# A change to a kernel

A Trainium2 kernel in raw Bass. Each change is traced through the code before it is run; then its result is given, and at the end why.

## The inputs

From the reference program:

~~~python
kernel_name = 'mk_macaron_d2_jaxref_r8_4db2c9'
~~~

The reference program's inputs, by name, type and shape:

~~~text
L0_attn_hidden_states: float32 [2, 1024, 512]
L0_attn_qkv_w: float32 [12288, 512]
L0_attn_out_w: float32 [512, 4096]
L0_attn_gate_w: float32 [4096, 512]
L0_attn_norm_w: float32 [4096]
L0_ffn_W_base: float32 [512, 512]
L0_ffn_b_base: float32 [512]
L0_ffn_W_gate: float32 [8, 512]
L0_ffn_A: float32 [8, 16, 512]
L0_ffn_B: float32 [8, 512, 16]
L1_attn_wq: float32 [512, 512]
L1_attn_bq: float32 [512]
L1_attn_wk: float32 [512, 128]
L1_attn_bk: float32 [128]
L1_attn_wv: float32 [512, 128]
L1_attn_bv: float32 [128]
L1_ffn_Wq: float32 [64, 512]
L1_ffn_Wr: float32 [48, 64]
L1_ffn_aux_keys: float32 [128, 64]
L1_ffn_aux_values: float32 [128, 512]
L1_ffn_Wvd: float32 [32, 512]
L1_ffn_Wvu: float32 [512, 32]
L1_ffn_Wu1: float32 [128, 512]
L1_ffn_bu1: float32 [128]
L1_ffn_Wu2: float32 [1, 128]
L1_ffn_bu2: float32 [1]
L1_ffn_gate_w1: float32 []
L1_ffn_gate_bias: float32 []
L1_ffn_log_rel: float32 [128]
~~~

## The kernel

This version passes the check below. Parts that the changes do not touch are left out, as marked.

~~~python
from contextlib import ExitStack
import numpy as np
import concourse.bass as bass
from concourse import mybir
# ... lines 5 to 10 stand in the diff
P = 128
D = 512
KC = D // P
NT = 16
T = NT * P
B = 2
# ... lines 17 to 22 stand in the diff
GT = T // G
CH = GT // P
BOT, RDIM, NSLOT, VB = 64, 48, 128, 32
H, KV, HD = 32, 8, 16
REP = H // KV
QK = H + KV
NSPLIT = 6
KS = NSPLIT * HD
HALF = P // 2
VW = 32
SENTINEL, TAKEN, TAKEN_LINE = -3.0e38, -3.3e38, -3.2e38
LOW = -1.0e30
GELU_SCALE = float(np.sqrt(2.0 / np.pi))
def fixed_below(value, n):
    return type(value) is int and value < n
class Chain:
    def __init__(self, eng, sem):
        self.eng, self.sem, self.n, self.base = eng, sem, 0, 0
    def beside(self, ins):
        self.n += 1
        ins.then_inc(self.sem, 1)
    def __call__(self, ins):
        self.n += 1
        ins.then_inc(self.sem, 1)
        self.eng.wait_ge(self.sem, self.base + self.n)
def apart(eng, sem):
    eng.sem_inc(sem, 1)
def looped(chains, eng, start, stop, steps, body):
    (chain,) = chains if chains else (None,)
    with eng.Fori(start, stop) as i:
# ... lines 53 to 61 left out
def program(nc, a, out):
    ctx = ExitStack()
    with ctx:
        def sb(name, shape, dt=F32, where=ctx):
            return where.enter_context(nc.sbuf_tensor(name, shape, dt))
        sems = {}
        def sem(name):
            if name not in sems:
                sems[name] = ctx.enter_context(nc.semaphore(name))
            return sems[name]
        psum = ctx.enter_context(nc.psum_tensor("psum", [P, 8, 512], F32))
        bank = [psum[:, i, :] for i in range(8)]
# ... lines 74 to 76 left out
        ones = sb("ones", [P, P])
# ... lines 78 to 88 left out
        x_dram = nc.dram_tensor("x_kept", [NT, P, D], F32, kind="Internal").ap()
# ... lines 90 to 142 left out
        rope = sb("rope", [P, TB, 2, HD], where=actx)
        qkb = sb("qkb", [P, 2, QK, HD], where=actx)
        rot = sb("rot", [P, 2, QK, HD], where=actx)
        rg = sb("rg", [P, 2, 2, 384], where=actx)
        pr = sb("pr", [P, 2, 2, NSLOT], where=actx)
        prt = sb("prt", [P, 2, 2, NSLOT], where=actx)
        gc = sb("gc", [P, 2, 2, P], where=actx)
        gt = sb("gt", [P, 2, 2, P], where=actx)
        gg = sb("gg", [P, 2, P], where=actx)
        actx.close()
        rec = sb("rec", [P, 4, 2, 2], where=tctx)
        qs = sb("qs", [P, 2, TB, 2, KS], BF16, where=tctx)
        ks = sb("ks", [P, TB, KS], BF16, where=tctx)
        qst = sb("qst", [P, 4, 2, TB * P], BF16, where=tctx)
        kst = sb("kst", [P, 2, TB * P], BF16, where=tctx)
        qup = sb("qup", [P, 2, 2, TB * P], BF16, where=tctx)
        kup = sb("kup", [P, 2, TB * P // 2], BF16, where=tctx)
        vst = sb("vst", [P, 2, TB, VW], where=tctx)
        pp = sb("pp", [P, 8, 512], where=tctx)
        m1 = sb("m1", [P, 2, TB], where=tctx)
        nm = sb("nm", [P, 2, 2 * TB], BF16, where=tctx)
        nmt = sb("nmt", [4 * TB, P], BF16, where=tctx)
        pvs = xb[:, 1, :]
        qr = xb[:, 0, 0:2 * TB * HD].rearrange("p (t j d) -> p t j d", t=TB, j=2)
        kr = xn[:, 0, 0:TB * HD].rearrange("p (t d) -> p t d", t=TB)
        osb = sb("osb", [P, 512], where=tctx)
        oo = sb("oo", [P, 2, 4, 2, HD], where=tctx)
        tctx.close()
        lctx = ExitStack()
        l_xn = sb("l_xn", [P, 2, D], where=lctx)
# ... lines 173 to 184 stand in the diff
        dt_tab = sb("dt_tab", [P, 2, P], where=lctx)
        kdec = sb("kdec", [P, LH], where=lctx)
        bdec = sb("bdec", [P, LH], where=lctx)
        nwh = sb("nwh", [P, LH], where=lctx)
        qT = sb("qT", [P, 2, GT], where=lctx)
        kvt = sb("kvt", [P, 2, CH, 2, P], where=lctx)
        kT = sb("kT", [P, GT], where=lctx)
        gate = sb("gate", [P, GT], where=lctx)
        qd = sb("qd", [P, GT], where=lctx)
        ktok = sb("ktok", [P, GT], where=lctx)
        sc = sb("sc", [P, GT], where=lctx)
        kvs = sb("kvs", [P, CH, P], where=lctx)
        at = sb("at", [P, GT], where=lctx)
        at2 = sb("at2", [P, GT], where=lctx)
        y1 = sb("y1", [P, GT], where=lctx)
        y_hi = sb("y_hi", [P, GT], F32R, where=lctx)
        y_lo = sb("y_lo", [P, GT], F32R, where=lctx)
        rnorm = sb("rnorm", [P, NT], where=lctx)
        lctx.close()
        PHASES = ["ffn_a", "lin", "ffn_b", "mem_a", "att", "mem_b"]
        phase_done = {p: sem(f"{p}_done") for p in PHASES}
        x_loaded, consts_loaded = sem("x_loaded"), sem("consts_loaded")
        pe_steps, act_steps = sem("pe_steps"), sem("act_steps")
        dve_steps, pool_steps = sem("dve_steps"), sem("pool_steps")
        RAISED = {}
        for what in ("bn", "xn", "xt", "xhi", "xlo"):
            RAISED[what] = {p: NT for p in PHASES}
        for what in ("ve", "sd", "norm"):
            RAISED[what] = {p: 1 for p in PHASES}
        RAISED["used"] = {"ffn_a": NT // 2, "ffn_b": NT // 2, "mem_a": NT // 2, "att": NT, "mem_b": NT // 2}
# ... lines 215 to 228 left out
        def enter(eng, phase):
            if before(phase) is not None:
# ... lines 231 to 242 left out
        def stats_dve(dve, chain, phase):
# ... lines 244 to 246 left out
            chain(dve.tensor_tensor(d[:, :], stats[:, :, 1], stats[:, :, 4], ALU.subtract))
# ... lines 248 to 252 left out
            chain(dve.reciprocal(rstd[:, :], rstd[:, :]))
# ... lines 254 to 262 left out
        def norm_dve(dve, phase, t, s, first, buf=None):
            buf = xn if buf is None else buf
            if not first:
                dve.wait_ge(sem("xt"), past(phase, "xt") + t - 1)
            dve.tensor_scalar(buf[:, s, :], x[:, t, :], rstd[:, bass.ds(t, 1)], nmr[:, bass.ds(t, 1)],
                              ALU.mult, ALU.add).then_inc(sem("xn"), 1)
        def norm_act(act, t, s):
            act.activation(xn[:, s, :], x[:, t, :], ACT.Identity, scale=rstd[:, bass.ds(t, 1)],
                           bias=nmr[:, bass.ds(t, 1)]).then_inc(sem("xn"), 1)
# ... lines 272 to 275 left out
        def transpose_pe(pe, phase, t, s, first, ps, buf=None):
            buf = xn if buf is None else buf
# ... lines 278 to 283 left out
        def hi_act(act, phase, t, s, used, ps, xh=None):
            xh = xt_hi if xh is None else xh
            act.wait_ge(sem("xt"), past(phase, "xt") + t + 1)
            if used is not None:
                act.wait_ge(sem("used"), past(phase, "used") + used)
            act.activation(xh[:, s, :, :], ps[:, :].rearrange("p (k n) -> p k n", k=KC), ACT.Copy)\
               .then_inc(sem("xhi"), 1)
        def lo_dve(dve, phase, t, s, ps, xh=None, xl=None):
            xh, xl = (xt_hi, xt_lo) if xh is None else (xh, xl)
            dve.wait_ge(sem("xhi"), past(phase, "xhi") + t + 1)
            dve.tensor_tensor(xl[:, s, :, :], ps[:, :].rearrange("p (k n) -> p k n", k=KC),
                              xh[:, s, :, :].bitcast(F32), ALU.subtract).then_inc(sem("xlo"), 1)
        def product_pe(pe, ps, s, hi, lo, c0, c1_, xh=None, xl=None, stop=True):
            xh, xl = (xt_hi, xt_lo) if xh is None else (xh, xl)
# ... lines 298 to 304 left out
        def exists(n, limit):
            return type(n) is not int or 0 <= n < limit
# ... lines 307 to 373 left out
        def ffn_act(act, phase):
            def pair(q, r):
# ... lines 376 to 379 left out
                if exists(q, NP):
# ... lines 381 to 385 left out
                    act.activation(hwt[:, :, :], FFN_H[:, 0:2 * P].rearrange("p (s n) -> p s n", s=2), ACT.Copy)\
# ... lines 387 to 395 left out
        def ffn_dve(dve, chain, phase):
            def route(q, r):
# ... lines 398 to 400 left out
                apart(dve, sem("apart_dve"))
                chain.beside(dve.max(top[:, 0, :], lg[:, 0, 0:8]))
                chain(dve.max(top[:, 1, :], lg[:, 1, 0:8]))
                dve.tensor_tensor(lgm[:, :, :], lg[:, :, 0:8], top[:, :, 0:1].to_broadcast([P, 2, 8]), ALU.subtract)\
                   .then_inc(sem("lg"), 1)
                chain(dve.tensor_copy(rep[:, :, 0:2], top[:, :, 0:2]))
                apart(dve, sem("apart_dve"))
# ... lines 408 to 413 left out
                chain(dve.tensor_reduce(rsum[:, 0, :], rw[:, :, :], AX, ALU.add))
                chain(dve.reciprocal(rsum[:, 1, :], rsum[:, 0, :]))
# ... lines 416 to 439 left out
                    los_dve(dve, phase, q + 1, 1 - r)
                if exists(q, NP):
                    route(q, r)
                if exists(q - 1, NP):
                    next_stats(q - 1)
            pairs(dve, chain, 2 * 11, pair)
            dve.wait_ge(sem("x"), past(phase, "x") + NT)
            dve.sem_inc(phase_done[phase], 1)
        QQ, KK, VV, GG = range(4)
        PJ = bank[0]
        PKV = [bank[1], bank[2]]
        TS, KVP, ATP = bank[3], bank[4], bank[5]
        OUTP = [bank[6], bank[7]]
        SLOTS = LH * G
        KINDS = ["q", "k", "v", "g", "o"]
        FIRST_TILES = [0, 1, 2, 3]
        TILES_IN = {(0, QQ): [4], (0, KK): [5], (0, VV): [6, 7],
                    (1, QQ): [8, 9], (1, KK): [10, 11, 12], (1, VV): [13, 14, 15]}
        def tiles_in(k, kind):
            return TILES_IN.get((k, kind), []) if type(k) is int else []
        def c_(c):
            return slice(c * P, (c + 1) * P)
        def heads(eng, chain, steps, slot):
            def head(h, first):
                for g in range(G):
                    slot(4 * h + g, h, g, h if g >= 1 else h - 1, h if g >= 2 else h - 1,
                         not first or g >= 1, not first or g >= 2, True)
            head(0, True)
            looped([chain] if chain else [], eng, 1, LH, steps, lambda h: head(h, False))
# ... lines 469 to 478 stand in the diff
                for w, xs in ((w_hi, xa_hi), (w_hi, xa_lo), (w_lo, xa_hi)):
                    for k in range(KC):
                        last = pe.matmul(PJ[:, :], w[:, kind, k, :], xs[:, k, g * GT:(g + 1) * GT],
                                         start=(n == 0), stop=(n == 3 * KC - 1))
                        n += 1
                last.then_inc(sem(f"proj_{KINDS[kind]}"), 1)
            def project_kv(half, h, g, between=None):
                if half == 0:
                    pe.wait_ge(sem("w_lo_k"), h + 1)
                    pe.wait_ge(sem("w_lo_v"), h + 1)
                for c in (0, 1):
                    t0 = g * GT + (2 * half + c) * P
                    n = 0
                    for xs, w in ((xa_hi, w_hi), (xa_lo, w_hi), (xa_hi, w_lo)):
                        for k in range(KC):
                            last = pe.matmul(PKV[half][:, c * 256:(c + 1) * 256].rearrange("p (a n) -> p a n", a=2),
                                             xs[:, k, t0:t0 + P], w[:, KK:VV + 1, k, :],
                                             start=(n == 0), stop=(n == 3 * KC - 1))
                            n += 1
                            if between and n % 6 == 2:
                                between(2 * c + n // 6)
                last.then_inc(sem("proj_kv"), 1)
            def turned(k, kind):
                later = tiles_in(k, kind)
                return (lambda n: turn(later[n]) if n < len(later) else None) if later else None
            def slot(k, h, g, h1, h2, has1, has2, has0):
                r, r1 = g % 2, (g + 1) % 2
                m, g1 = k - 1, (g - 1) % G
                if has0:
                    if has2:
                        pe.wait_ge(sem("act_g"), k - 1)
                    if fixed_below(h, 1):
                        pe.wait_ge(sem("xlo"), past("lin", "xlo") + CH * (g + 1))
                    project(QQ, h, g)
                    for t in tiles_in(k, QQ):
                        turn(t)
                if has1:
                    pe.wait_ge(sem("act_kv"), 2 * (m + 1))
                    if has2:
                        pe.wait_ge(sem("masked"), m)
                    for c in range(CH):
                        mm = pe.transpose(TS[:, c_(c)], kvt[:, r1, c, 0, :], ident[:, :])
                    mm.then_inc(sem("tr_k"), 1)
                if has0:
                    project_kv(0, h, g, turned(k, KK))
                if has1:
                    pe.wait_ge(sem("ktok_ready"), m + 1)
                    if has2:
                        pe.wait_ge(sem("kv_ready"), m)
# ... lines 528 to 533 stand in the diff
                        mm = pe.matmul(TS[:, c_(c)], kT[:, c_(c)], qT[:, r1, c_(c)], start=True, stop=True)
                    mm.then_inc(sem("score_ps"), 1)
                if has2:
                    pe.wait_ge(sem("w_lo_o"), h2 + 1)
                    pe.wait_ge(sem("y_lo_ready"), k - 1)
                def output(c):
                    u = 4 * (k - 2) + c
                    if fixed_below(u, 2):
                        pe.wait_ge(sem("xlo"), past("lin", "xlo") + NT)
                    if not fixed_below(u, 2):
                        pe.wait_ge(sem("acc_done"), u - 1)
                    for n, (l, w) in enumerate(((y_hi, ow_hi), (y_hi, ow_lo), (y_lo, ow_hi))):
                        mm = pe.matmul(OUTP[c % 2][:, :], l[:, c_(c)], w[:, :], start=(n == 0), stop=(n == 2))
                    mm.then_inc(sem("out_ps"), 1)
                if has0:
                    project_kv(1, h, g, output if has2 else turned(k, VV))
                elif has2:
                    for c in range(CH):
                        output(c)
                if has1:
                    if has0:
                        pe.wait_ge(sem("act_q"), k + 1)
                    else:
                        pe.wait_ge(sem("act_g"), k - 1)
                    project(GG, h1, g1)
                    pe.wait_ge(sem("masked"), m + 1)
                    pe.wait_ge(sem("qd_ready"), m + 1)
                    pe.wait_ge(sem("kv_ready"), m + 1)
                    if has2:
                        pe.wait_ge(sem("at_ready"), m)
                    for c in range(CH):
                        state = (c - 1) % CH if c or g1 % 2 else None
                        pe.matmul(ATP[:, c_(c)], kvt[:, r1, c, 1, :], sc[:, c_(c)], start=True, stop=state is None)
                        if state is not None:
                            mm = pe.matmul(ATP[:, c_(c)], kvs[:, state, :], qd[:, c_(c)], start=False, stop=True)
                    mm.then_inc(sem("at_ps"), 1)
            heads(pe, None, 0, slot)
            pe.wait_ge(sem("sq_done"), SLOTS)
            pe.wait_ge(sem("act_g"), SLOTS)
            for t in range(NT):
                mm = pe.matmul(bank[0][:, 2 * t:2 * t + 2], sq[:, t * P:(t + 1) * P], ones[:, 0:2],
                               start=True, stop=True)
            mm.then_inc(sem("ss_ps"), 1)
        def lin_act(act):
            stats_act(act, "lin")
# ... lines 579 to 585 stand in the diff
                if h is not None:
                    over, times = {4: ("out_ps", 4 * G), KK: ("proj_kv", 2 * G), VV: ("proj_kv", 2 * G)}.get(
                        kind, (f"proj_{KINDS[kind]}", G))
                    act.wait_ge(sem(over), times * (h + 1))
                if kind == 4:
# ... lines 591 to 597 stand in the diff
                whi(kind, 0, None)
            def slot(k, h, g, h1, h2, has1, has2, has0):
                r, r1 = g % 2, (g + 1) % 2
                m = k - 1
                more = has0 and not (type(h) is int and h == LH)
                if has0:
                    for t in tiles_in(k, QQ):
                        hi(t)
                    act.wait_ge(sem("proj_q"), k + 1)
# ... lines 607 to 613 stand in the diff
                    act.wait_ge(sem("tr_k"), m + 1)
                    if has2:
                        act.wait_ge(sem("score_ps"), m)
                    act.activation(kT[:, :], TS[:, :], ACT.Copy).then_inc(sem("kT_ready"), 1)
                if has0:
                    for half, kind in ((0, KK), (1, VV)):
                        for t in tiles_in(k, kind):
# ... lines 621 to 627 stand in the diff
                        whi(VV, h + 1, h)
                if has1:
# ... lines 630 to 636 stand in the diff
                    if has2:
                        act.wait_ge(sem("sq_done"), m)
                    act.activation(at[:, :], ATP[:, :], ACT.Copy).then_inc(sem("at_ready"), 1)
                    if has2:
                        act.wait_ge(sem("out_ps"), 4 * m)
                        if g == 1 and has0:
                            whi(4, h, h - 1)
                    act.wait_ge(sem("y1_ready"), m + 1)
                    act.activation(y_hi[:, :], y1[:, :], ACT.Copy, scale=nwh[:, bass.ds(h1, 1)])\
                       .then_inc(sem("y_hi_ready"), 1)
            heads(act, None, 0, slot)
            act.wait_ge(sem("ss_ve"), 1)
# ... lines 649 to 664 stand in the diff
            def slot(k, h, g, h1, h2, has1, has2, has0):
                r1 = (g + 1) % 2
                m, g1 = k - 1, (g - 1) % G
                for t in tiles_in(k, QQ) + tiles_in(k, KK):
                    normalise(t)
                if has1:
                    dve.wait_ge(sem("act_kv"), 2 * (m + 1))
                    if has2:
                        dve.wait_ge(sem("kv_ps"), m)
                        dve.wait_ge(sem("at_ps"), m)
                    dve.tensor_scalar(ktok[:, :].rearrange("p (c n) -> p c n", c=CH), kvt[:, r1, :, 0, :],
                                      kdec[:, bass.ds(h1, 1)], None, ALU.mult).then_inc(sem("ktok_ready"), 1)
                    dve.wait_ge(sem("tab_loaded"), 16 * (h1 + 1))
                    dve.wait_ge(sem("act_q"), m + 1)
                    dve.tensor_tensor(qd[:, :].rearrange("p (c n) -> p c n", c=CH),
                                      qT[:, r1, :].rearrange("p (c n) -> p c n", c=CH),
                                      dt_tab[:, 1, :].unsqueeze(1).to_broadcast([P, CH, P]), ALU.mult)\
                       .then_inc(sem("qd_ready"), 1)
                    dve.wait_ge(sem("kv_ps"), m + 1)
                    for c in range(CH - g1 % 2):
                        if g1 % 2 == 0 and c == 0:
                            chain(dve.tensor_copy(kvs[:, 0, :], KVP[:, c_(0)]))
                        else:
                            chain(dve.scalar_tensor_tensor(kvs[:, c, :], kvs[:, (c - 1) % CH, :],
                                                           bdec[:, bass.ds(h1, 1)], KVP[:, c_(c)],
                                                           ALU.mult, ALU.add))
                    dve.sem_inc(sem("kv_ready"), 1)
                    dve.wait_ge(sem("score_ps"), m + 1)
                    dve.tensor_tensor(sc[:, :].rearrange("p (c n) -> p c n", c=CH),
# ... lines 694 to 699 stand in the diff
                    if fixed_below(k, 3):
                        dve.wait_ge(sem("acc_zero"), 1)
                    for c in range(CH):
                        u = 4 * (k - 2) + c
                        tt = ((g - 2) % G) * CH + c
                        dve.wait_ge(sem("out_ps"), u + 1)
                        dve.tensor_tensor(x[:, tt, :], OUTP[c % 2][:, :], x[:, tt, :], ALU.add)\
                           .then_inc(sem("acc_done"), 1)
                if has1:
                    dve.wait_ge(sem("act_g"), m + 1)
                    dve.wait_ge(sem("at_ready"), m + 1)
                    if has2:
                        dve.wait_ge(sem("y_hi_ready"), m)
                    dve.scalar_tensor_tensor(y1[:, :], gate[:, :], 1.0, at[:, :], ALU.add, ALU.mult)\
                       .then_inc(sem("y1_ready"), 1)
                    dve.wait_ge(sem("y_hi_ready"), m + 1)
# ... lines 716 to 722 stand in the diff
                              1.0 / (LH * P), EPS, ALU.mult, ALU.add).then_inc(sem("ss_ve"), 1)
            dve.wait_ge(sem("ss_sd"), 1)
            chain(dve.reciprocal(rnorm[:, :], rnorm[:, :]))
            for n in range(XL):
                dve.wait_ge(sem(f"x_back{n}"), 16)
            with dve.Fori(0, G) as g:
                for c in range(CH):
                    t = CH * g + c
                    dve.scalar_tensor_tensor(x[:, t, :], x[:, t, :], rnorm[:, bass.ds(t, 1)], x_in[:, t, :],
                                             ALU.mult, ALU.add).then_inc(sem("lin_x"), 1)
                for c in range(CH):
                    dve.wait_ge(sem("lin_x"), CH * g + (c + 1))
                    bn_dve(dve, "ffn_b", CH * g + c)
            dve.wait_ge(sem("lin_x"), NT)
            dve.sem_inc(phase_done["lin"], 1)
        def lin_pool(pool, chain):
            def wlo(kind, n):
                pool.wait_ge(sem(f"w_hi_{KINDS[kind]}"), n + 1)
                if kind == 4:
                    pool.tensor_tensor(ow_lo[:, :], ow_raw[:, :], ow_hi[:, :].bitcast(F32), ALU.subtract)\
# ... lines 743 to 750 stand in the diff
            def slot(k, h, g, h1, h2, has1, has2, has0):
                m, g1 = k - 1, (g - 1) % G
                if fixed_below(k, 3) and has2:
                    pool.wait_ge(sem("x_kept"), 16)
                    pool.wait_ge(sem("xn"), past("lin", "xn") + NT)
                    pool.memset(x[:, :, :], 0.0).then_inc(sem("acc_zero"), 1)
# ... lines 757 to 762 stand in the diff
                    if g == 1 and has0 and has2:
                        wlo(4, h)
                    pool.wait_ge(sem("at_ready"), m + 1)
                    chain(pool.tensor_tensor(at2[:, :], at[:, :], at[:, :], ALU.mult))
                    part = sq[:, g1 * GT:(g1 + 1) * GT]
                    chain(pool.tensor_tensor(part, part, at2[:, :], ALU.add))
                    pool.wait_ge(sem("y1_ready"), m + 1)
                    pool.sem_inc(sem("sq_done"), 1)
            heads(pool, chain, 8, slot)
        def lin_sync(sp):
            sp.dma_start(kdec[:, :], a["kdec"]).then_inc(sem("lin_consts"), 16)
            sp.dma_start(bdec[:, :], a["bdec"]).then_inc(sem("lin_consts"), 16)
            sp.dma_start(nwh[:, :], a["norm_w"]).then_inc(sem("lin_consts"), 16)
            sp.dma_start(w_raw[:, :, :, :], a["w_heads"][0]).then_inc(sem("w_loaded"), 16)
            sp.dma_start(ow_raw[:, :], a["ow_heads"][0]).then_inc(sem("ow_loaded"), 16)
            sp.dma_start(dt_tab[:, :, :], a["decay"][0]).then_inc(sem("tab_loaded"), 16)
            sp.dma_start(x_dram.rearrange("t p n -> p t n"), x[:, :, :]).then_inc(sem("x_kept"), 16)
            def head(n):
                sp.wait_ge(sem("w_lo_g"), n)
                sp.dma_start(w_raw[:, :, :, :], a["w_heads"][n]).then_inc(sem("w_loaded"), 16)
                sp.wait_ge(sem("w_lo_o"), n)
                sp.dma_start(ow_raw[:, :], a["ow_heads"][n]).then_inc(sem("ow_loaded"), 16)
                sp.wait_ge(sem("masked"), 4 * n)
                sp.wait_ge(sem("qd_ready"), 4 * n)
                sp.dma_start(dt_tab[:, :, :], a["decay"][n])\
                  .then_inc(sem("tab_loaded"), 16)
            with sp.Fori(1, LH) as n:
                head(n)
            sp.wait_ge(sem("w_lo_g"), LH)
            sp.dma_start(w_raw[:, :, :, :], a["w_heads"][0]).then_inc(sem("w_loaded"), 16)
# ... lines 793 to 825 left out
        def mem_prep_act(act):
            act.wait_ge(sem("mp_rk"), 1)
            act.activation(small[0:RDIM, P:2 * P], bank[0][0:RDIM, 0:NSLOT], ACT.Copy).then_inc(sem("mp_rk_sb"), 1)
            act.wait_ge(sem("mp_v2"), 1)
            act.activation(v2t[0:VB, :], bank[1][0:VB, 0:NSLOT], ACT.Copy).then_inc(sem("mp_v2_sb"), 1)
            act.wait_ge(sem("mp_m"), 1)
            act.activation(small2[0:BOT, 0:P], bank[2][0:BOT, 0:NSLOT], ACT.Copy).then_inc(sem("mp_m_sb"), 1)
            act.wait_ge(sem("mp_v3"), 1)
            act.activation(v3[:, :], bank[3][:, :], ACT.Copy).then_inc(sem("mp_v3_sb"), 1)
            for k in range(KC):
                act.wait_ge(sem("mp_w"), k + 1)
                act.activation(kc(W1F)[:, k, 0:P], bank[4 + k][:, 0:P], ACT.Copy, scale=float(1 / np.sqrt(RDIM)))\
                   .then_inc(act_steps, 1)
                act.activation(kc(W1F)[:, k, P:2 * P], bank[4 + k][:, P:2 * P], ACT.Copy, scale=float(1 / np.sqrt(BOT)))\
                   .then_inc(act_steps, 1)
            act.wait_ge(act_steps, 2 * KC)
            for n, (raw, hi, _) in enumerate(MEM_SPLITS):
                act.activation(hi, raw, ACT.Copy).then_inc(sem("mem_hi"), 1)
        def split_att_act(act):
            act.wait_ge(sem("att_loaded"), ATT_LOADED)
            for raw, hi, _ in ATT_SPLITS:
                act.activation(hi, raw, ACT.Copy).then_inc(sem("att_hi"), 1)
        def split_lo_pool(pool, splits, name):
            for n, (raw, hi, lo) in enumerate(splits):
                pool.wait_ge(sem(f"{name}_hi"), n + 1)
                pool.tensor_tensor(lo, raw, hi.bitcast(F32), ALU.subtract).then_inc(sem(f"{name}_lo"), 1)
        MEM_A = [psum[:, 2:4, :], psum[:, 4:6, :]]
        MEM_Y = [bank[6], bank[7]]
        def mem_pe(pe, phase):
            pe.wait_ge(sem("ls"), past(phase, "ls") + 1)
            pe.matmul(MEM_Y[0][:, 0:2], ones[:, :], lsum[:, 0:2], start=True, stop=True).then_inc(sem("lm"), 1)
# ... lines 857 to 884 left out
        def mem_act(act, phase):
            act.wait_ge(sem("vh"), past(phase, "vh") + 1)
            act.activation(lv[:, :], lv[:, :], ACT.Ln, bias=1.0, accum_out=lsum[:, 0:1]).then_inc(sem("lv"), 1)
            def pair(q, r):
                if exists(q - 1, NP):
# ... lines 890 to 892 left out
                    act.activation(prt[:, 1 - r, :, :], MEM_A[1 - r][:, :, 384:512], ACT.Copy).then_inc(sem("prt"), 1)
# ... lines 894 to 898 left out
                if exists(q - 1, NP):
                    act.wait_ge(sem("learned"), past(phase, "learned") + q)
                    act.activation(th1[:, 1 - r, :], lrn[:, 1 - r, :], ACT.Tanh, scale=0.5).then_inc(sem("t1"), 1)
                    for s in (0, 1):
# ... lines 903 to 905 left out
                        act.activation(xb[:, s, :], x[:, t, :], ACT.Identity, scale=hr[:, bass.ds(t, 1)],
                                       bias=hn[:, bass.ds(t, 1)]).then_inc(sem("xb"), 1)
                    act.wait_ge(sem("u"), past(phase, "u") + q)
                    act.activation(th2[:, 1 - r, :], uu[:, 1 - r, :], ACT.Tanh, scale=0.5).then_inc(sem("t2"), 1)
                if exists(q, NP):
                    act.wait_ge(sem("cubic"), past(phase, "cubic") + q + 1)
                    act.activation(gt[:, r, :, :], gc[:, r, :, :], ACT.Tanh, scale=GELU_SCALE).then_inc(sem("gt"), 1)
# ... lines 913 to 921 left out
        def mem_pool(pool, chain, phase):
            def cubic(q, r):
# ... lines 924 to 928 left out
                apart(pool, sem("apart_pool"))
# ... lines 930 to 940 left out
            def gate_in(q, r):
                pool.wait_ge(sem("t1"), past(phase, "t1") + q + 1)
                apart(pool, sem("apart_pool"))
                chain(pool.tensor_scalar(gu_in[:, :], th1[:, r, :], 1.25, 1.25, ALU.mult, ALU.add))
                chain(pool.tensor_tensor(gu_in[:, :], gu_in[:, :], nv[:, bass.ds(2 * q, 2)], ALU.add))
                for s1, s2, op0, op1 in ((0.0, 5.0, ALU.max, ALU.min), (-0.5, 1.0 / 1.5, ALU.add, ALU.mult),
                                         (0.0, 1.0, ALU.max, ALU.min)):
                    apart(pool, sem("apart_pool"))
                    chain(pool.tensor_scalar(gu_in[:, :], gu_in[:, :], s1, s2, op0, op1))
                apart(pool, sem("apart_pool"))
# ... lines 951 to 960 left out
        def mem_dve(dve, chain, phase):
# ... lines 962 to 967 left out
            dve.sem_inc(sem("ls"), 1)
            dve.wait_ge(sem("lm"), past(phase, "lm") + 1)
            chain(dve.tensor_scalar(mean1[:, 0:1], MEM_Y[0][:, 0:1], 1.0 / T, 1e-6, ALU.mult, ALU.add))
            chain(dve.reciprocal(mean1[:, 1:2], mean1[:, 0:1]))
            dve.tensor_scalar(nv[:, :], lv[:, :], mean1[:, 1:2], 0.5, ALU.mult, ALU.mult).then_inc(sem("nv"), 1)
            dve.wait_ge(sem("nv"), past(phase, "nv") + 1)
            def learned(q, r):
                dve.wait_ge(sem("gelu"), past(phase, "gelu") + q + 1)
                chain(dve.tensor_reduce(gm[:, 0, :], gg[:, :, :], AX, ALU.add))
                dve.tensor_scalar(lrn[:, r, :], gm[:, 0, :], sc3[:, 0:1], None, ALU.add).then_inc(sem("learned"), 1)
            def route(q, r):
# ... lines 979 to 985 left out
                apart(dve, sem("apart_dve"))
                for s, done in ((0, chain.beside), (1, chain)):
                    done(dve.max(mtop[:, s, :], rg[:, r, s, 0:P]))
                apart(dve, sem("apart_dve"))
# ... lines 990 to 995 left out
                dve.tensor_reduce(nmx[:, r, :], am, AX, ALU.max, negate=True).then_inc(sem("am"), 1)
            def add(q, r):
# ... lines 998 to 1000 left out
                chain(dve.reciprocal(gm[:, 3, :], psm[:, r, :]))
# ... lines 1002 to 1024 left out
            dve.sem_inc(phase_done[phase], 1)
# ... lines 1026 to 1050 left out
        def qkv_pool(pool):
            def tile(t, s, first, last, pos):
# ... lines 1053 to 1056 left out
                for half in (0, 1):
                    lo_, hi_ = half * (HD // 2), (1 - half) * (HD // 2)
# ... lines 1059 to 1070 left out
        def qkv_dve(dve, chain):
# ... lines 1072 to 1112 left out
            dve.sem_inc(sem("att_qkv"), 1)
# ... lines 1114 to 1135 left out
        def att_pe(pe):
# ... lines 1137 to 1173 left out
            def maxima(kv, d):
# ... lines 1175 to 1182 left out
                apart(pe, sem("apart_pe"))
# ... lines 1184 to 1214 left out
            def step(kv, st):
                if (e := at_step(st, -15, 16)) is not None:
# ... lines 1217 to 1221 left out
                for i in range(4):
                    if i == 2:
                        for j, offset in ((0, -14), (1, -10)):
                            if (dq := at_step(st, offset, TB)) is not None:
# ... lines 1226 to 1236 left out
                if (d := at_step(st, 11, TB)) is not None:
                    turn_out(kv, d)
                if (d := at_step(st, -3, TB)) is not None:
                    maxima(kv, d)
            walk(None, pe, 0, step)
        def att_act(act):
            act.wait_ge(sem("att_qkv"), 1)
            def keys(kv, e):
# ... lines 1245 to 1250 left out
                act.activation(kst[0:KS, e % 2, :], TRB[0:KS, :], ACT.Copy).then_inc(sem("stack_sb"), 1)
            def queries(kv, d, j):
# ... lines 1253 to 1258 left out
                act.activation(qst[0:KS, d % 4, j, :], TRB[0:KS, :], ACT.Copy).then_inc(sem("stack_sb"), 1)
            def step(kv, st):
                g, e = SPAN * kv + st, at_step(st, -15, 16)
                if exists(g, SPAN * KV):
                    for i in range(4):
# ... lines 1264 to 1266 left out
                        act.activation(pp[:, 4 * (st % 2) + i, :], ST[i % 2][:, :], ACT.Exp, scale=0.25)\
                           .then_inc(sem("probs"), 1)
                        if i == 0 and e is not None:
                            keys(kv, e)
                elif e is not None:
                    keys(kv, e)
                for j, offset in ((0, -14), (1, -10)):
                    if (d := at_step(st, offset, TB)) is not None:
                        queries(kv, d, j)
                d = at_step(st, 8, TB)
                if d is not None and exists(4 * kv + d, UNITS):
# ... lines 1278 to 1280 left out
                    act.activation(pvs[:, :], PV[:, :], ACT.Copy).then_inc(sem("pv_sb"), 1)
                d = at_step(st, 11, TB)
                if d is not None and exists(4 * kv + d, UNITS):
# ... lines 1284 to 1287 left out
                    act.activation(osb[:, :], TR[:, :], ACT.Copy).then_inc(sem("out_read"), 1)
                d = at_step(st, -3, TB)
                if d is not None and exists(4 * kv + d, UNITS):
# ... lines 1291 to 1294 left out
                    act.activation(nmt[:, :], TRB[0:2 * PAIR * TB, 0:P], ACT.Copy).then_inc(sem("nmt_ready"), 1)
            walk(None, act, 0, step)
        def att_dve(dve, chain):
            def step(kv, st):
                d, pos = (st + 12) // TB, (st + 12) % TB
                u = 4 * kv + d
                if exists(u, UNITS):
                    if pos == 0 and not fixed_below(u, 1):
                        dve.wait_ge(sem("nm_ready"), u)
                    for i in range(2 * pos, 2 * pos + 2):
                        dve.wait_ge(sem("score2"), 16 * u + (i + 1))
                        dve.tensor_reduce(m1[:, i // TB, i % TB:i % TB + 1], SB[i % 2].rearrange("p h n -> p (h n)"),
                                          AX, ALU.max).then_inc(sem("max_read"), 1)
                if pos == TB - 1 and exists(u, UNITS):
# ... lines 1309 to 1313 left out
                    dve.scalar_tensor_tensor(nm[:, 1, :], flat_m, -1.0, nm[:, 0, :], ALU.mult, ALU.subtract)\
                       .then_inc(sem("nm_ready"), 1)
                d = at_step(st, 12, TB)
                if d is not None and exists(4 * kv + d, UNITS):
# ... lines 1318 to 1321 left out
                    dve.reciprocal(rec[:, :, :, :].rearrange("p i j h -> p i (j h)"),
# ... lines 1323 to 1332 left out
            dve.sem_inc(phase_done["att"], 1)
        def att_pool(pool, chain):
            pool.wait_ge(sem("att_qkv"), 1)
            def stack(src, res, row, order):
                (h0, *hs), (m0, *ms), (l0,) = order
                apart(pool, sem("apart_pool"))
                chain(pool.tensor_copy(row(h0), src))
                chain(pool.tensor_tensor(res, src, row(h0), ALU.subtract))
                apart(pool, sem("apart_pool"))
                chain(pool.tensor_copy(row(m0), res))
                chain(pool.tensor_tensor(row(l0), res, row(m0), ALU.subtract))
                for i, first in [(i, h0) for i in hs] + [(i, m0) for i in ms]:
                    apart(pool, sem("apart_pool"))
                    chain(pool.tensor_copy(row(i), row(first)))
            def add(kv, d):
# ... lines 1348 to 1356 left out
                view = x[:, b * TB:(b + 1) * TB, bass.ds((kv + d // 4) * (REP * HD) + d % 2 * (PAIR * HD), PAIR * HD)]
                pool.tensor_tensor(view, view, oo[:, :, :, :, :].rearrange("p h i j d -> p (h i) (j d)"), ALU.add)\
                    .then_inc(sem("out_added"), 1)
            def queries(kv, e, pair):
# ... lines 1361 to 1363 left out
                stack(qk[:, t0:t0 + TB, bass.ds(kv * REP + PAIR * pair, PAIR), :], qr,
                      lambda i: qs[:, pair, :, :, i * HD:(i + 1) * HD], ((0, 2, 5), (1, 3), (4,)))
                pool.sem_inc(sem("q_stacked"), 1)
            def slot(kv, e):
# ... lines 1368 to 1370 left out
                stack(qk[:, t0:t0 + TB, bass.ds(H + kv, 1), :].rearrange("p t h d -> p t (h d)"), kr,
                      lambda i: ks[:, :, i * HD:(i + 1) * HD], ((0, 1, 4), (2, 3), (5,)))
                pool.sem_inc(sem("k_stacked"), 1)
# ... lines 1374 to 1378 left out
                apart(pool, sem("apart_pool"))
                chain(pool.tensor_copy(vst[:, e, :, 0:HD], vv[:, t0:t0 + TB, bass.ds(kv, 1), :]
                                       .rearrange("p t h d -> p t (h d)")))
                pool.sem_inc(sem("v_ready"), 1)
                add(kv, 2 * e - 3)
            def head(kv):
                slot(kv, 0)
                slot(kv, 1)
# ... lines 1387 to 1390 left out
        def att_sync(sp):
            def keys_up(kv, e):
                n = 2 * kv + e
                sp.wait_ge(sem("stack_sb"), TURNS * n + 1)
                if not fixed_below(n, 2):
                    apart(sp, sem("apart_sp"))
                    sp.wait_ge(sem("score2"), 32 * (n - 1))
                apart(sp, sem("apart_sp"))
                sp.dma_start(kup[HALF:P, e, :], kst[0:HALF, e, 512:1024]).then_inc(sem("k_up"), 16)
            def queries_up(kv, d, j):
                u = 4 * kv + d
                sp.wait_ge(sem("stack_sb"), stacks_done(kv, d, j))
                if not fixed_below(u, 2):
                    apart(sp, sem("apart_sp"))
                    sp.wait_ge(sem("score2"), 16 * (u - 1))
                apart(sp, sem("apart_sp"))
                sp.dma_start(qup[HALF:P, d % 2, j, :], qst[0:HALF, d, j, :]).then_inc(sem("q_up"), 16)
            def maxima(kv, d):
# ... lines 1409 to 1412 left out
                apart(sp, sem("apart_sp"))
# ... lines 1414 to 1449 left out
        def _(act):
# ... lines 1451 to 1454 left out
            for raw, hi, _ in FFN_SPLITS:
                act.activation(hi, raw, ACT.Copy).then_inc(sem("ffn_hi"), 1)
            act.wait_ge(consts_loaded, 16)
            act.activation(identb[:, :], ident[:, :], ACT.Copy).then_inc(sem("identb_ready"), 1)
# ... lines 1459 to 1500 left out
        def _(dve):
            chain = Chain(dve, dve_steps)
            chain(dve.memset(ones[:, :], 1.0))
# ... lines 1504 to 1510 left out
            dve.sem_inc(sem("hb_ready"), 1)
# ... lines 1512 to 1547 left out
def decay_tables():
    f = np.float32
    slope = ((1.0 / 2.0 ** (8.0 / LH)) ** (np.arange(LH) + 1.0) * (1.0 - 1 / (32 - 1 + 1e-05) + 1e-05)).astype(f)
# ... lines 1551 to 1556 left out
    both = np.stack([diag, np.broadcast_to(q[:, None, :], diag.shape)], axis=2)
    block = np.broadcast_to(np.exp(-slope * P).T, (P, LH))
    return both.astype(f), np.ascontiguousarray(k.T).astype(f), np.ascontiguousarray(block).astype(f)
# ... lines 1560 to 1564 left out
    both = np.stack([np.concatenate([c, c], 1), np.concatenate([-s, s], 1)], axis=1)
# ... lines 1566 to 1570 left out
def kernel(**inputs):
# ... lines 1572 to 1577 left out
    arr["x"] = i["L0_attn_hidden_states"].reshape(T, D)
    arr["ident"] = np.eye(P, dtype=f)
    arr["b_base"] = rows(i["L0_ffn_b_base"])
    arr["w_base_t"] = chunked(i["L0_ffn_W_base"].T)
    a_t = i["L0_ffn_A"].reshape(E * R, D).T
    arr["w_ag_t"] = chunked(np.concatenate([a_t, i["L0_ffn_W_gate"].T, np.zeros((D, 256 - P - E), f)], axis=1))
    arr["lora_b_t"] = i["L0_ffn_B"].transpose(0, 2, 1).reshape(E * R, D)
    qkv = i["L0_attn_qkv_w"].reshape(LH, 3, P, KC, P)
    gw = i["L0_attn_gate_w"].reshape(LH, 1, P, KC, P)
    arr["w_heads"] = np.concatenate([qkv, gw], axis=1).transpose(0, 4, 1, 3, 2)
    arr["ow_heads"] = i["L0_attn_out_w"].T.reshape(LH, P, D)
    arr["norm_w"] = i["L0_attn_norm_w"].reshape(LH, P).T
# ... lines 1590 to 1595 left out
    arr["wr_t"] = i["L1_ffn_Wr"].T
    arr["keys_t"] = i["L1_ffn_aux_keys"].T
    arr["values_t"] = chunked(i["L1_ffn_aux_values"].T).reshape(P, KC * NSLOT)
    arr["wvd_t"] = chunked(i["L1_ffn_Wvd"].T).reshape(P, KC * VB)
    arr["wvu_t"] = i["L1_ffn_Wvu"].T
    arr["wu1_t"] = chunked(i["L1_ffn_Wu1"].T)
# ... lines 1602 to 1607 left out
    aps = {n: nc.dram_tensor(f"in_{n}", v.shape, F32, kind="ExternalInput").ap() for n, v in arr.items()}
    out = nc.dram_tensor("out_x", (T, D), F32, kind="ExternalOutput").ap()
    program(nc, aps, out)
    r = _run(nc, [{f"in_{n}": v for n, v in arr.items()}], core_ids=[0])
    return np.asarray(r.results[0]["out_x"]).reshape(B, T // B, D)
~~~

## The check

Each version is built for the chip and then run in the instruction-level simulator with its race detector on. The run must end, and the outputs must be finite and agree with the reference within bounds. A version can fail by a data race, a semaphore race, a deadlock, NaN or inf, wrong values, a read of memory that it has not written, or a refusal by the build. The simulator fills memory that was never written with NaN and refuses most reads of bytes that still belong to an earlier tile.

## Change 1, to the kernel above

~~~diff
--- before.py
+++ after.py
@@ -5,6 +5,7 @@
 F32 = mybir.dt.float32
 F32R = mybir.dt.float32r
 BF16 = mybir.dt.bfloat16
+F16 = mybir.dt.float16
 ALU = mybir.AluOpType
 ACT = mybir.ActivationFunctionType
 AX = mybir.AxisListType.X
@@ -17,6 +18,7 @@
 XL = 4
 TB = NT // B
 EPS = 1e-5
+X_UP, W_TOP, W_LEAST = 1024.0, 2.0 ** 15, 1e-30
 E, R = 8, 16
 LH = 32
 G = 4
@@ -173,12 +175,17 @@
         back = ExitStack()
         x_in = sb("x_in", [P, NT, D], where=back)
         back.close()
-        xa_hi = sb("xa_hi", [P, KC, T], F32R, where=lctx)
-        xa_lo = sb("xa_lo", [P, KC, T], F32R, where=lctx)
+        xa_hi = sb("xa_hi", [P, KC, T], F16, where=lctx)
+        xa_lo = sb("xa_lo", [P, KC, T], F16, where=lctx)
         sq = sb("sq", [P, T], where=lctx)
         w_raw = sb("w_raw", [P, 4, KC, P], where=lctx)
-        w_hi = sb("w_hi", [P, 4, KC, P], F32R, where=lctx)
-        w_lo = sb("w_lo", [P, 4, KC, P], F32R, where=lctx)
+        w_hi = sb("w_hi", [P, 4, KC, P], F16, where=lctx)
+        w_lo = sb("w_lo", [P, 4, KC, P], F16, where=lctx)
+        w_max = sb("w_max", [P, 2], where=lctx)
+        w_sum = sb("w_sum", [P, 2], where=lctx)
+        w_up = sb("w_up", [P, LH + 1], where=lctx)
+        w_down = sb("w_down", [P, LH + 1], where=lctx)
+        w_half = sb("w_half", [P, LH + 1], where=lctx)
         ow_raw = sb("ow_raw", [P, D], where=lctx)
         ow_hi = sb("ow_hi", [P, D], F32R, where=lctx)
         ow_lo = sb("ow_lo", [P, D], F32R, where=lctx)
@@ -469,10 +476,15 @@
             slot(SLOTS, LH, 0, LH - 1, LH - 1, True, True, False)
             slot(SLOTS + 1, LH, 1, LH, LH - 1, False, True, False)
         def lin_pe(pe):
+            def bound(n):
+                pe.wait_ge(sem("w_max"), n + 1)
+                pe.matmul(KVP[:, 3 * P:3 * P + 2], ones[:, :], w_max[:, :], start=True, stop=True)\
+                  .then_inc(sem("w_bound"), 1)
             def turn(t):
                 transpose_pe(pe, "lin", t, t % 2, t < 2, OUTP[t % 2], l_xn)
             for t in FIRST_TILES:
                 turn(t)
+            bound(0)
             def project(kind, h, g):
                 pe.wait_ge(sem(f"w_lo_{KINDS[kind]}"), h + 1)
                 n = 0
@@ -528,6 +540,8 @@
                     for c in range(CH - g1 % 2):
                         mm = pe.matmul(KVP[:, c_(c)], ktok[:, c_(c)], kvt[:, r1, c, 1, :], start=True, stop=True)
                     mm.then_inc(sem("kv_ps"), 1)
+                    if has0 and g == 2:
+                        bound(h + 1)
                     pe.wait_ge(sem("kT_ready"), m + 1)
                     pe.wait_ge(sem("act_q"), m + 1)
                     for c in range(CH):
@@ -579,7 +593,8 @@
             def hi(t):
                 act.wait_ge(sem("xt"), past("lin", "xt") + t + 1)
                 act.activation(xa_hi[:, :, t * P:(t + 1) * P],
-                               OUTP[t % 2].rearrange("p (k n) -> p k n", k=KC), ACT.Copy).then_inc(sem("xhi"), 1)
+                               OUTP[t % 2].rearrange("p (k n) -> p k n", k=KC), ACT.Copy, scale=X_UP)\
+                   .then_inc(sem("xhi"), 1)
             for t in FIRST_TILES:
                 hi(t)
             def whi(kind, n, h):
@@ -591,7 +606,7 @@
                     act.wait_ge(sem("ow_loaded"), 16 * (n + 1))
                     act.activation(ow_hi[:, :], ow_raw[:, :], ACT.Copy).then_inc(sem("w_hi_o"), 1)
                 else:
-                    act.wait_ge(sem("w_loaded"), 16 * (n + 1))
+                    act.wait_ge(sem("w_scaled"), 4 * n + (kind + 1))
                     act.activation(w_hi[:, kind, :, :], w_raw[:, kind, :, :], ACT.Copy)\
                        .then_inc(sem(f"w_hi_{KINDS[kind]}"), 1)
             for kind in range(5):
@@ -607,7 +622,9 @@
                     if has2:
                         act.wait_ge(sem("at_ps"), k - 1)
                         act.wait_ge(sem("qd_ready"), k - 1)
-                    act.activation(qT[:, r, :], PJ[:, :], ACT.Silu).then_inc(sem("act_q"), 1)
+                    if g == 0 and not (type(h) is int and h == LH):
+                        act.wait_ge(sem("w_unscale"), h + 1)
+                    act.activation(qT[:, r, :], PJ[:, :], ACT.Silu, scale=w_down[:, bass.ds(h, 1)]).then_inc(sem("act_q"), 1)
                     if g == 3:
                         whi(QQ, h + 1, h)
                 if has1:
@@ -621,7 +638,8 @@
                             hi(t)
                         act.wait_ge(sem("proj_kv"), 2 * k + (half + 1))
                         act.activation(kvt[:, r, 2 * half:2 * half + 2, :, :],
-                                       PKV[half].rearrange("p (c a n) -> p c a n", c=2, a=2), ACT.Silu)\
+                                       PKV[half].rearrange("p (c a n) -> p c a n", c=2, a=2), ACT.Silu,
+                                       scale=w_down[:, bass.ds(h, 1)])\
                            .then_inc(sem("act_kv"), 1)
                     if g == 3:
                         whi(KK, h + 1, h)
@@ -630,7 +648,8 @@
                     act.wait_ge(sem("proj_g"), m + 1)
                     if has2:
                         act.wait_ge(sem("y1_ready"), m)
-                    act.activation(gate[:, :], PJ[:, :], ACT.Tanh, scale=0.5).then_inc(sem("act_g"), 1)
+                    act.activation(gate[:, :], PJ[:, :], ACT.Tanh, scale=w_half[:, bass.ds(h1, 1)])\
+                       .then_inc(sem("act_g"), 1)
                     if g == 0 and has0:
                         whi(GG, h, h - 1)
                     act.wait_ge(sem("at_ps"), m + 1)
@@ -649,16 +668,35 @@
             act.activation(rnorm[:, :], rnorm[:, :], ACT.Sqrt).then_inc(sem("ss_sd"), 1)
         def lin_dve(dve, chain):
             stats_dve(dve, chain, "lin")
+            def biggest(n):
+                dve.wait_ge(sem("w_loaded"), 16 * (n + 1))
+                dve.tensor_reduce(w_max[:, :], w_raw[:, :, :, :].rearrange("p (a j) k n -> p a (j k n)", a=2), AX,
+                                  ALU.max, apply_absolute_value=True).then_inc(sem("w_max"), 1)
+            def scale(n):
+                dve.wait_ge(sem("w_bound"), n + 1)
+                chain(dve.tensor_copy(w_sum[:, :], KVP[:, 3 * P:3 * P + 2]))
+                apart(dve, sem("apart_dve"))
+                chain(dve.tensor_tensor(w_sum[:, 0:1], w_sum[:, 0:1], w_sum[:, 1:2], ALU.add))
+                chain(dve.tensor_scalar(w_sum[:, 0:1], w_sum[:, 0:1], 1.0 / W_TOP, W_LEAST, ALU.mult, ALU.max))
+                dve.reciprocal(w_up[:, bass.ds(n, 1)], w_sum[:, 0:1]).then_inc(sem("w_scale"), 1)
+                chain(dve.tensor_scalar(w_down[:, bass.ds(n, 1)], w_sum[:, 0:1], 1.0 / X_UP, None, ALU.mult))
+                chain(dve.tensor_scalar(w_half[:, bass.ds(n, 1)], w_sum[:, 0:1], 0.5 / X_UP, None, ALU.mult))
+                dve.sem_inc(sem("w_unscale"), 1)
             def normalise(t):
                 dve.wait_ge(sem("xhi"), past("lin", "xhi") + t + 1)
-                dve.tensor_tensor(xa_lo[:, :, t * P:(t + 1) * P], OUTP[t % 2].rearrange("p (k n) -> p k n", k=KC),
-                                  xa_hi[:, :, t * P:(t + 1) * P].bitcast(F32), ALU.subtract)\
+                dve.scalar_tensor_tensor(xa_lo[:, :, t * P:(t + 1) * P],
+                                         OUTP[t % 2].rearrange("p (k n) -> p k n", k=KC), X_UP,
+                                         xa_hi[:, :, t * P:(t + 1) * P], ALU.mult, ALU.subtract)\
                    .then_inc(sem("xlo"), 1)
                 if t + 2 < NT:
                     norm_dve(dve, "lin", t + 2, t % 2, False, l_xn)
             for t in (0, 1):
                 norm_dve(dve, "lin", t, t, True, l_xn)
-            for t in FIRST_TILES:
+            biggest(0)
+            for t in FIRST_TILES[:2]:
+                normalise(t)
+            scale(0)
+            for t in FIRST_TILES[2:]:
                 normalise(t)
             dve.wait_ge(sem("lin_consts"), 48)
             chain(dve.tensor_scalar(nwh[:, :], nwh[:, :], 0.5, None, ALU.mult))
@@ -694,6 +732,10 @@
                                       TS[:, :].rearrange("p (c n) -> p c n", c=CH),
                                       dt_tab[:, 0, :].unsqueeze(1).to_broadcast([P, CH, P]), ALU.mult)\
                        .then_inc(sem("masked"), 1)
+                    if has0 and g == 1:
+                        biggest(h + 1)
+                    if has0 and g == 2:
+                        scale(h + 1)
                 for t in tiles_in(k, VV):
                     normalise(t)
                 if has2:
@@ -716,7 +758,7 @@
                     dve.scalar_tensor_tensor(y_lo[:, :], y1[:, :], nwh[:, bass.ds(h1, 1)],
                                              y_hi[:, :].bitcast(F32), ALU.mult, ALU.subtract)\
                        .then_inc(sem("y_lo_ready"), 1)
-            heads(dve, chain, 14, slot)
+            heads(dve, chain, 14 + 5, slot)
             dve.wait_ge(sem("acc_done"), 4 * SLOTS)
             dve.wait_ge(sem("ss_ps"), 1)
             dve.tensor_scalar(rnorm[:, :], bank[0][:, 0:2 * NT].rearrange("p (t c) -> p t c", c=2)[:, :, 0],
@@ -743,8 +785,15 @@
                         .then_inc(sem("w_lo_o"), 1)
                 else:
                     pool.tensor_tensor(w_lo[:, kind, :, :], w_raw[:, kind, :, :],
-                                       w_hi[:, kind, :, :].bitcast(F32), ALU.subtract)\
+                                       w_hi[:, kind, :, :], ALU.subtract)\
                         .then_inc(sem(f"w_lo_{KINDS[kind]}"), 1)
+            def scaled(n):
+                pool.wait_ge(sem("w_scale"), n + 1)
+                for kind in range(4):
+                    apart(pool, sem("apart_pool"))
+                    pool.tensor_scalar(w_raw[:, kind, :, :], w_raw[:, kind, :, :], w_up[:, bass.ds(n, 1)], None,
+                                       ALU.mult).then_inc(sem("w_scaled"), 1)
+            scaled(0)
             for kind in range(5):
                 wlo(kind, 0)
             chain(pool.memset(sq[:, :], 0.0))
@@ -757,6 +806,8 @@
                 if has0 and g == 3:
                     for kind in (QQ, KK, VV):
                         wlo(kind, h + 1)
+                if has0 and g == 2:
+                    scaled(h + 1)
                 if has1:
                     if g == 0 and has0:
                         wlo(GG, h)
~~~

### Trace

1. The hunks, in order.
 - F16 alias and constants X_UP, W_TOP, W_LEAST.
 - xa_hi/xa_lo and w_hi/w_lo go to F16; new F32 w_max, w_sum `[P, 2]` and w_up, w_down, w_half `[P, 33]`.
 - PE: `bound(n)` writes KVP (bank 4) columns 384:386; called as `bound(0)`, then in g == 2 after the kv matmuls.
 - ACT: `hi` scaled by X_UP; `whi` waits w_scaled; Silu and Tanh take w_down and w_half.
 - DVE: `biggest`, `scale`, new `normalise`, split FIRST_TILES, steps 14 + 5.
 - Pool: `scaled` rewrites w_raw in place; `wlo` loses its bitcast.

2. Space and aliasing. G = 4, T = 2048, GT = 512, CH = 4. xa_hi was 4·2048·4 = 32768 bytes per partition; now xa_hi and xa_lo take 16384 each. x_in, allocated at the same place, is 16·512·4 = 32768 bytes, so it now covers both and ends exactly before sq. Does its reload need a new wait for xa_lo? `project` reads `(w_hi, xa_lo)` before `(w_lo, xa_hi)` in one group, and `project_kv` also ends on xa_hi, so a wait for the last projection covers both. The reload lines are left out. The space that `lctx` takes falls.

3. Value range. Normalised rows of 512 stay below about 22.7, so 1024 times that is 23200, inside fp16's range. w_sum is the sum over 128 partitions of two maxima, thus at least the largest |w|; scaled weights stay at or below 32768. With 256 similar maxima the top is a few hundred, and the residual stays far above fp16's smallest step. w_up is 32768/sum, w_down is (sum/32768)/1024 and w_half is half of that; the factors cancel. ACT computes func(scale·in + bias), as the Trainium skill's ScalarE page says, and a per-partition scale is allowed. Numerically sound.

4. Operands. `project` and `project_kv` have F16 on both sides. `scalar_tensor_tensor` in `normalise` has one PSUM input, OUTP, and SBUF xa_hi. Pool's operands are all SBUF. `ones` and w_max are both F32, written before the bound matmul. No illegal operand shows.

5. Start-up: can `scale(0)` deadlock? It waits w_bound 1, and PE reaches `bound(0)` after four turns. Turn 2 needs l_xn tile 2, made by `normalise(0)`; turn 3 needs tile 3, made by `normalise(1)` (t + 2 = 3). OUTP reuse for tiles 2 and 3 needs only the first two subtractions. Both `normalise` calls precede `scale(0)`. ACT's four `hi` calls precede `whi`, so w_scaled cannot block them. `scaled(0)` then gives w_scaled 4, and `whi(kind, 0)` waits for 1 to 4. The start runs through.

6. Steady trip, h = 1 (slots 4 to 7). In slot 4 Pool's `wlo(GG, 1)` brings w_lo_g to 2. SP's `head(2)` waits for it, after masked 4 from DVE slot 4, and loads w_raw: w_loaded 48. DVE's `biggest(2)` in slot 5 waits 16·3 = 48. In slot 6 PE's `bound(2)` waits w_max 3; DVE's `scale(2)` waits w_bound 3; Pool's `scaled(2)` waits w_scale 3; ACT's `whi(QQ, 2, 1)` in slot 6's successor, slot 7, waits 4·2 + 1 = 9. DVE reaches `scale` through kv_ps 6 and score_ps 6; PE gives the latter after `bound`, whose w_max came a slot earlier. ACT's at copy needs only sq_done m from Pool's previous slot. No cycle.

7. Last trip, h = 31: `biggest(32)` waits 16·33 = 528. SP loads once, then 31 times, then once more after `sp.wait_ge(sem("w_lo_g"), LH)`: 33 loads. Column 32 fits LH + 1. Slots 128 and 129 have has0 False. The w_unscale wait at h = 31, g = 0 is 32, long met.

8. Chain counts. CH - g1 % 2 over g = 0..3 is 3 + 4 + 3 + 4 = 14, and `scale` has five chained instructions: 19. Pool's `scaled` increments w_scaled directly, so 8 stands.

9. w_raw and small buffers. `biggest` reads w_raw after the load; Pool's overwrite follows w_max, w_bound and w_scale in turn. `wlo` reads after w_hi, which ACT raises after w_scaled. w_max's next write follows the w_bound wait in `scale`. w_down is guarded by `act.wait_ge(sem("w_unscale"), h + 1)`. These are ordered.

10. Are columns 384:386 of KVP overwritten before `scale` reads them? At g = 2, g1 = 1, so the kv matmuls write 3 chunks, columns 0:384. At g = 3 four chunks cover 384:512. kv_ready alone is no guard, because DVE raises it before `scale`; but PE also waits `ktok_ready` m + 1 of the next slot, which DVE issues after `scale`'s chained copy. Closed by that wait.

11. Bank 4 in slot g = 2 itself. PE does `mm.then_inc(sem("kv_ps"), 1)` and directly `bound(h + 1)`, writing KVP[:, 384:386] on all 128 partitions. DVE, past `dve.wait_ge(sem("kv_ps"), m + 1)`, runs three `scalar_tensor_tensor` reads of KVP chunks 0 to 2. Does anything put `bound` after those reads? Its only wait is `pe.wait_ge(sem("w_max"), n + 1)`, met by `biggest` in the previous slot. kv_ready m + 1 is not waited there; PE's last kv_ready wait was for m. Nor do the reads wait for w_bound, which first appears in `scale`, after them. So for h = 0, slot 2 (m = 1), kv_ps 2 releases DVE onto bank 4 while PE has another write to bank 4 next in its queue.

12. Do disjoint columns excuse it? The Trainium skill's PSUM page says a TensorE write and a VectorE read in one bank and 32-partition quadrant collide even at disjoint columns, and asks for semaphores by bank and quadrant. Both use all four quadrants. Bytes and accumulation are unharmed, since the kv groups are closed, but the bank access is unordered. The surrounding code keeps this rule: TS waits masked and kT_ready, PJ waits act_g and act_q, ATP waits at_ready.

13. Weighing. Start-up, counts, ranges and w_raw's in-place scaling hold. The one fault is in step 11, repeated in every head from slot 2: PE's `bound` write and DVE's KVP reads share bank 4 with no order between them. A detector that works by bytes alone would let it through; one that works by bank would report a conflict. The forecast is a PSUM bank race.

Verdict before the run: it fails with a data race (chance of passing: 36 in 100).

### Result

The version failed with a data race.

~~~text
PsumBankConflict: PSUM bank conflict (core 0): DVE READ(psum) and the earlier PE WRITE(psum) both use PSUM bank 4, partitions 0-31, and nothing orders them: the earlier instruction is PE instruction #740 and engine DVE is only synchronized with PE instructions through #739.
Prior Instruction I-13393 :  PE Matmult wait:S[w_max]>=2 out=[dt.float32@psum_set+2432:[[4096, 128], [1, 2]]] in=[dt.float32@w_max_set:[[2, 128], [1, 2]], dt.float32@ones_set:[[128, 128], [1, 128]]] start_tensor_calc=True stop_tensor_calc=True tile_size=(128, 128) tile_position=(0, 0)  update:S[w_bound]++1
Current Instruction I-8126 : DVE TensorScalarPtr wait:S[kv_ps]>=2 out=[dt.float32@kvs_set:[[512, 128], [1, 128]]] in=[dt.float32@kvs_set+384:[[512, 128], [1, 128]], dt.float32@bdec_set:[[32, 128], [1, 1]], dt.float32@psum_set+2048:[[4096, 128], [1, 128]]] op0=AluOpType.mult reverse0=False op1=AluOpType.add reverse1=False apply_transpose=False is_tensor_scalar_addr=False is_scalar_tensor_tensor=True is_tensor_tensor_scan=False negate_second_output=False  update:S[dve_steps]++1
~~~

## Trying a fix

Step 11 found this fault. In slot 2, `bound(1)` waits only w_max 2; it is the named PE Matmult writing psum+2432. The DVE kvs read at psum+2048, released by kv_ps 2, shares bank 4. The repair must hold `bound` until kv_ready m + 1; `bound(0)` needs nothing.

~~~diff
--- before.py
+++ after.py
@@ -542,4 +542,5 @@
                     mm.then_inc(sem("kv_ps"), 1)
                     if has0 and g == 2:
+                        pe.wait_ge(sem("kv_ready"), m + 1)
                         bound(h + 1)
                     pe.wait_ge(sem("kT_ready"), m + 1)
~~~

DVE raises kv_ready after its chained KVP reads, which need kv_ps but neither score_ps nor w_bound, so the new wait closes no cycle. The following `scale` copy is already covered by the next slot's ktok_ready. Moving `bound` later instead would trap output behind acc_done. No count or space changes. What remains is a second fault in a left-out line, such as the x_in reload over xa_lo, or numerical bounds; neither looks likely. Chance of passing: 85 in 100.

The patched version passed the check.

The run confirms that the added kv_ready wait orders `bound` after the KVP reads; the patched version was not run on a chip. It cures the fault, but holds PE's score matmuls behind those reads at g == 2. "must hold `bound` until kv_ready m + 1" is too strong: `bound` could precede the kv matmuls, after `pe.wait_ge(sem("kv_ready"), m)`. "Moving `bound` later instead would trap output" holds only where `bound` comes after `output(2)`, the first output of the slot that waits for an add which DVE makes after `scale`.

## Why change 1 failed

The deciding rule, from the Trainium skill's PSUM page, is order per bank and quadrant, not per byte. Before the change `pe.wait_ge(sem("kv_ready"), m)` and `ktok_ready` ordered every PE write to KVP against DVE's reads, and no PE write to KVP stood between a slot's kv_ps increment and those waits. A chip is at risk: that page measured PSUM_COLLISION and wrong data in colliding reads even at disjoint columns. Whether these two overlap in time there is not run.

The trace in hindsight. Step 11 decided it; the message has the same pair and slot.

- Step 12, "Bytes and accumulation are unharmed": the PSUM page says colliding reads mostly return wrong data, at disjoint columns too.
- Step 3, "the top is a few hundred": 256 equal maxima give 32768 / 256 = 128.
- Step 6, "needs only sq_done m": the at copy also waits `act.wait_ge(sem("at_ps"), m + 1)`; PE reaches that increment only after `output`, whose acc_done adds follow `scale` on DVE. Neither `bound` nor `scale` waits for that at copy, so there is still no cycle.

Step 13's doubt is settled: between two engines in PSUM the detector works by bank and quadrant. Step 2 left the x_in reload open, its lines being left out; the check of the patched version reported no race there.

To carry over. When an added matmul borrows spare columns of a PSUM bank that another engine reads, check that waits order it against every access that another engine makes to that bank and quadrant. Look first at a matmul issued after the increment that releases the reader.
